# A change to a kernel

A Trainium2 kernel in raw Bass. Each change is traced through the code before it is run; then its result is given, and at the end why.

## The inputs

From the reference program:

~~~python
kernel_name = 'mk_flamingo_gated_d4_seqx_r8_de5c3e'
~~~

The reference program's inputs, by name, type and shape:

~~~text
x: float32 [32, 64, 256]
ctx_2048: float32 [32, 64, 256]
mask_BxSxS2_ff0: float32 [32, 64, 64]
g_xattn: float32 [4]
g_ffn: float32 [4]
L0_xattn_w: float32 [256]
L0_xattn_u: float32 [256]
L0_ffn_Wg: float32 [704, 256]
L0_ffn_Wu: float32 [704, 256]
L0_ffn_Wd: float32 [256, 704]
L0_ffn_Wr: float32 [8, 256]
L0_ffn_Ag: float32 [8, 16, 256]
L0_ffn_Bg: float32 [8, 704, 16]
L0_ffn_Au: float32 [8, 16, 256]
L0_ffn_Bu: float32 [8, 704, 16]
L0_ffn_Ad: float32 [8, 16, 704]
L0_ffn_Bd: float32 [8, 256, 16]
L1_ffn_w_gate_up: float32 [2048, 256]
L1_ffn_w_proj: float32 [256, 1024]
L2_xattn_wq: float32 [256, 256]
L2_xattn_bq: float32 [256]
L2_xattn_wk: float32 [256, 256]
L2_xattn_bk: float32 [256]
L2_xattn_wv: float32 [256, 256]
L2_xattn_bv: float32 [256]
L2_xattn_wo: float32 [256, 256]
L2_xattn_bo: float32 [256]
L2_ffn_gate_w: float32 [1024, 256]
L2_ffn_gate_b: float32 [1024]
L2_ffn_val_w: float32 [1024, 256]
L2_ffn_val_b: float32 [1024]
L2_ffn_out_w: float32 [256, 1024]
L2_ffn_out_b: float32 [256]
L3_xattn_Wq: float32 [64, 64]
L3_xattn_bq: float32 [64]
L3_xattn_Wk: float32 [64, 64]
L3_xattn_bk: float32 [64]
L3_xattn_Wv: float32 [64, 64]
L3_xattn_bv: float32 [64]
L3_xattn_Wo: float32 [64, 64]
L3_xattn_bo: float32 [64]
L3_ffn_W1: float32 [1024, 256]
L3_ffn_W2: float32 [256, 1024]
L3_ffn_W3: float32 [1024, 256]
~~~

## The kernel

This version passes the check below. Parts that the changes do not touch are left out, as marked.

~~~python
import concourse.bass as bass
from concourse import mybir
from contextlib import ExitStack
F32 = mybir.dt.float32
BF16 = mybir.dt.bfloat16
F16 = mybir.dt.float16
I32 = mybir.dt.int32
ACT = mybir.ActivationFunctionType
ALU = mybir.AluOpType
AX = mybir.AxisListType.X
P = 128
BATCH, SEQ, DIM = 32, 64, 256
# ... lines 13 to 29 left out
H3, D3 = 8, 8
PHASE = {n: i for i, n in enumerate(("wkv", "moe", "conv", "ternary", "attn2", "bit", "attn3", "had"))}
class Chain:
    def __init__(self, eng, sem):
        self.eng, self.sem, self.n, self.loop = eng, sem, 0, None
# ... lines 35 to 39 left out
        self.loop, self.before = (i, links), self.n
# ... lines 41 to 44 left out
def flamingo_kernel(nc, a, out):
    ctx = ExitStack()
    with ctx:
        def sb(name, shape, dt=F32):
            return ctx.enter_context(nc.sbuf_tensor("sb_" + name, shape, dt))
        def sem(name):
            return ctx.enter_context(nc.semaphore(name))
# ... lines 52 to 192 left out
        def wkv_scalar(act, link, ph):
            def block_(b):
# ... lines 195 to 198 left out
                for n, (buf, sign) in enumerate(((a_new, 1.0), (e_new, -1.0), (a_old, 1.0), (e_old, -1.0))):
# ... lines 200 to 306 left out
        PLACE0 = {mv_: k for k, mv_ in enumerate(ORDER0)}
# ... lines 308 to 320 left out
        def moe_tensor(pe, ph):
# ... lines 322 to 351 left out
            def block_(b, last):
# ... lines 353 to 358 left out
                for k, w in enumerate((agT, auT)):
# ... lines 360 to 430 left out
        def moe_vector(dve, link, ph):
            def wide(v):
                return v.unsqueeze(2).broadcast_to([P, BT, E0])
# ... lines 434 to 442 left out
            for b in range(BLOCKS):
# ... lines 444 to 454 left out
                d8 = down8.unsqueeze(1).broadcast_to([P, BT, E0])
# ... lines 456 to 467 left out
                nc.vector.tensor_copy(
                    hot_wide.rearrange("p k t (e r) -> p (k t) e r", e=E0),
                    hot.rearrange("p k t e -> p (k t) e").unsqueeze(3).broadcast_to([P, 4 * BT, E0, R0])
# ... lines 471 to 513 left out
        def conv_tensor(pe, ph):
# ... lines 515 to 522 left out
            def block_(b, last):
                pe.wait_ge(xg_ready, 2 * b + 2)
                for tap in range(TILES - 1, -1, -1):
                    l0 = PAD - 2 - 2 * tap
                    for g in range(G1):
                        rows = slice(SEQ * (g % 2), SEQ * (g % 2) + SEQ)
                        o = bank[4 + g // 2][rows, :].rearrange("p (b l) -> p b l", b=BB)[:, :, l0:SEQ]
# ... lines 530 to 570 left out
        def conv_vector(dve, link, ph):
            link(nc.vector.memset(xg[:, :, :, 0:PAD], 0.0))
            nc.vector.memset(xg[SEQ:P, :, :, W1 - 1:W1], 0.0).then_inc(pad_ready, 1)
            def twice(b):
                dve.wait_ge(xn_ready, BLOCKS * ph + b + 1)
                nc.vector.tensor_copy(
                    xn_twice.rearrange("p t g (w i) -> p (t g) w i", w=2),
                    xn[:, :, :].rearrange("p t (g i) -> p (t g) i", g=G1).unsqueeze(2).broadcast_to([P, BT * G1, 2, SEQ])
# ... lines 579 to 652 left out
        def ternary_signs(act):
            for n, dst in enumerate(tern_dsts):
# ... lines 655 to 695 left out
        def ternary_tensor(pe, ph):
            pe.wait_ge(tern_ready, 1)
            def gate_up(b, m):
                if m >= 2:
                    pe.wait_ge(t_h, MC * b + m - 1)
                for half in range(2):
                    for c in range(KC):
                        for n, xs in enumerate((x_hi, x_lo)):
                            ins = nc.tensor.matmul(bank[2 * (m % 2) + half],
                                                   wgu[:, c, half * FF1 + m * P:half * FF1 + (m + 1) * P], xs[:, c, :],
# ... lines 706 to 817 left out
        def had_butterflies(pool, link, ph):
            pool.wait_ge(w2_in, 16)
            pool.wait_ge(tern_ready, 1)
            for n in range(20):
# ... lines 822 to 827 left out
                src, dst = (w2n, w2b) if n // 2 % 2 == 0 else (w2b, w2n)
                def pairs(v):
                    return v.rearrange("p c (n two h) -> p (c n) two h", two=2, h=1 << n // 2)
                ins = nc.gpsimd.tensor_tensor(pairs(dst)[:, :, n % 2, :], pairs(src)[:, :, 0, :],
                                              pairs(src)[:, :, 1, :], (ALU.add, ALU.subtract)[n % 2])
# ... lines 833 to 846 left out
        def had_tensor(pe, ph):
            def gate_up(b, m):
                if m >= 2:
                    pe.wait_ge(f_h, MC * b + m - 1)
                for half, w in enumerate((w1T, w3T)):
                    for c in range(KC):
                        ins = nc.tensor.matmul(bank[2 * (m % 2) + half], w[:, c, m * P:(m + 1) * P], xT3[:, c, :],
# ... lines 854 to 930 left out
        hm2, hm3 = consts[:, 0:H2 // 2], consts[:, 8:8 + H3]
# ... lines 932 to 936 left out
        def quantise(link, src, mid, dst, factor, least, qs=qs, top=None):
            link(nc.vector.tensor_reduce(out=amax[:, :], in_=src, axis=AX, op=ALU.max, apply_absolute_value=True))
# ... lines 939 to 943 left out
            for t in range(BT):
                ins = nc.vector.tensor_scalar(mid[:, t, :], src[:, t, :], qr[:, t:t + 1], ROUND, ALU.mult, ALU.add)
# ... lines 946 to 1016 left out
        def attn2_sync(sp, ph):
# ... lines 1018 to 1020 left out
            for dst, n in ((bv_b, "bv2"), (bo_b, "bo2")):
                sp.dma_start(dst, a[n].rearrange("(o n) -> o n", o=1).broadcast_to([P, DIM])).then_inc(a2_in, 16)
# ... lines 1023 to 1025 left out
            for k, n in enumerate(("wq2", "wo2")):
                sp.dma_start(w_nat[:, k, :, :], a[n].rearrange("(c p) n -> p c n", p=P)).then_inc(a2_in, 16)
        def attn2_ctx(sp, ph):
            src = a["ctx_t"].rearrange("(c p) (b k) -> p c b k", p=P, k=SEQ)
            def load(b):
                for c in range(KC):
                    for w in range(2):
                        sp.dma_start(ctd_[:, c, :, w, :], src[:, c, bass.ds(b * BB, BB), :]).then_inc(ctd_in, 16)
# ... lines 1034 to 1074 left out
        def attn2_prep_scalar(act):
            act.wait_ge(w2_done, 1)
            for k, (dst, scl) in enumerate(((wqT2, sq_b), (woT2, so_b))):
# ... lines 1078 to 1080 left out
        def attn2_tensor(pe, ph):
            pe.wait_ge(a2_w_ready, 1)
            def turn_ints(src, i):
                for c in range(KC):
                    for t in range(BT):
                        ins = nc.tensor.transpose(bf_bank(i)[:, c * BTOK + t * P:c * BTOK + (t + 1) * P],
                                                  src[:, t, c * P:(c + 1) * P], ident_h[:, :])
# ... lines 1088 to 1104 left out
            def scores(b, t):
                if t >= 2:
                    pe.wait_ge(sc_read, BT * b + t - 1)
                for hf in range(2):
                    pe.wait_ge(km_ready, 2 * (BT * b + t) + hf + 1)
                    for k in range(2):
                        rows = slice(k * SEQ, (k + 1) * SEQ)
                        ins = nc.tensor.matmul(bank[2 * (t % 2) + hf][rows, :],
# ... lines 1113 to 1218 left out
        def attn2_gpsimd(pool, link, ph):
            pool.wait_ge(bo_ready, 1)
            with pool.Fori(0, BLOCKS) as b:
                pool.wait_ge(k2_ready, b + 1)
                for t in range(BT):
                    for hf in range(2):
                        if t > 0:
                            pool.wait_ge(scored, 2 * (BT * b + t - 1) + hf + 1)
                        for k in range(2):
                            keys = kT2[:, hf, t * P + k * SEQ:t * P + (k + 1) * SEQ]
                            ins = nc.gpsimd.tensor_tensor(km_[:, hf, k, :, :],
                                                          keys.unsqueeze(1).broadcast_to([P, 8, SEQ]),
                                                          hm2.unsqueeze(2).broadcast_to([P, 8, SEQ]), ALU.mult)
                        ins.then_inc(km_ready, 1)
                    if t == 1:
                        xs = x[:, bass.ds(BT * b, BT), :]
                        nc.gpsimd.tensor_tensor(xs, xs, bo_b.unsqueeze(1).broadcast_to([P, BT, DIM]),
                                                ALU.add).then_inc(bo_added, 1)
        def attn2_vector(dve, link, ph):
            dve.wait_ge(masks_in, 16)
            def first(b, t):
# ... lines 1240 to 1254 left out
                for hf in range(2):
                    s = sc[:, t % 2, 8 * hf:8 * hf + 8, :]
                    ins = nc.vector.scalar_tensor_tensor(
                        out=s, in0=bank[2 * (t % 2) + hf].rearrange("p (h k) -> p h k", h=8), scalar=D2 ** -0.5,
                        in1=mask[:, bass.ds(BT * b + t, 1), :].broadcast_to([P, 8, SEQ]), op0=ALU.mult, op1=ALU.add)
# ... lines 1260 to 1263 left out
                nc.vector.tensor_tensor(s, s, m2[:, 0, :].unsqueeze(2).broadcast_to([P, H2, SEQ]),
                                        ALU.subtract).then_inc(sc_shift, 1)
            def second(b, t):
# ... lines 1267 to 1269 left out
                nc.vector.tensor_tensor(
                    o_mid[:, t, :].rearrange("p (n w d) -> p n w d", w=2, d=D2),
                    o[:, :, 0:2 * D2].rearrange("p n (w d) -> p n w d", w=2),
                    m2[:, 1, :].rearrange("p (n w) -> p n w", w=2).unsqueeze(3).broadcast_to([P, H2 // 2, 2, D2]),
# ... lines 1274 to 1330 left out
        def bit_sync(sp):
            sp.wait_ge(tern_ready, 1)
            for k, (n, c) in enumerate((("gwT2", KC), ("vwT2", KC), ("owT2", MC))):
                sp.dma_start(raw[:, k * 2048:(k + 1) * 2048].rearrange("p (c n) -> p c n", c=c),
                             a[n].rearrange("(c p) n -> p c n", p=P)).then_inc(bit_raw_in, 16)
            for dst, n, w in ((gb_b[:, 0, :], "gb2", FF2), (gb_b[:, 1, :], "vb2", FF2), (ob_b, "ob2", DIM)):
                sp.dma_start(dst, a[n].rearrange("(o n) -> o n", o=1).broadcast_to([P, w])).then_inc(bit_b_in, 16)
# ... lines 1338 to 1468 left out
        def bit_gpsimd(pool, link, ph):
            pool.wait_ge(ob_ready, 1)
            with pool.Fori(0, BLOCKS) as b:
                for t in range(BT):
# ... lines 1473 to 1480 left out
                    if t == 0:
                        xs = x[:, bass.ds(BT * b, BT), :]
                        nc.gpsimd.tensor_tensor(xs, xs, ob_b.unsqueeze(1).broadcast_to([P, BT, DIM]),
                                                ALU.add).then_inc(ob_added, 1)
        def bit_vector(dve, link, ph):
            dve.wait_ge(bit_b_in, 48)
            nc.vector.tensor_scalar(ob_b, ob_b, gates[:, 6:7], None, ALU.mult).then_inc(ob_ready, 1)
            link(nc.vector.tensor_scalar(gam[:, 2:3], gam[:, 2:3], gates[:, 6:7], None, ALU.mult))
            def gate_value(b, t, before=None):
                for f in range(2):
                    n = 2 * t + f
                    if n >= 2:
                        dve.wait_ge(bh_ready, 8 * b + n - 1)
                    elif before is not None:
                        dve.wait_ge(bh_ready, 8 * before + n + 7)
                    dve.wait_ge(b_gv, 8 * b + n + 1)
                    for k, (dst, done) in enumerate(((bg, bg_ready), (bv, bv_ready))):
                        nc.vector.scalar_tensor_tensor(
                            out=dst[:, f, :], in0=bank[2 * (n % 3) + k], scalar=tok_scale[:, k, t:t + 1],
                            in1=gb_b[:, k, f * 512:(f + 1) * 512], op0=ALU.mult, op1=ALU.add).then_inc(done, 1)
            def to_ints(b, t):
                dve.wait_ge(bh_ready, 8 * b + 2 * t + 2)
                if t == 0:
                    dve.wait_ge(x_done, updated(ph, b))
                elif t >= 2:
                    dve.wait_ge(out_read, (BT - 1) * b + t - 1)
                h, j = bh[:, t % 2, :], slice(t % 2, t % 2 + 1)
                link(nc.vector.tensor_reduce(out=hmax[:, j], in_=h, axis=AX, op=ALU.max, apply_absolute_value=True))
                link(nc.vector.tensor_scalar(hmax[:, j], hmax[:, j], 1e-5, 1.0 / 127.0, ALU.max, ALU.mult))
                link(nc.vector.reciprocal(hrec[:, j], hmax[:, j]))
                link(nc.vector.tensor_scalar(hmax[:, j], hmax[:, j], gam[:, 2:3], None, ALU.mult))
                link(nc.vector.tensor_scalar(h, h, hrec[:, j], ROUND, ALU.mult, ALU.add))
                if t >= 2:
                    dve.wait_ge(bh_turned, BT * b + t - 1)
                nc.vector.tensor_scalar(bh_int[:, t % 2, :], h, -ROUND, 127.0, ALU.add, ALU.min).then_inc(bh_int_ready, 1)
            def finish(b, t):
                if t == 0:
                    dve.wait_ge(ob_added, b + 1)
                dve.wait_ge(b_out, BT * b + t + 1)
                xs = x[:, BT * b + t, :]
                nc.vector.scalar_tensor_tensor(
                    out=xs, in0=bank[7][:, (t % 2) * DIM:(t % 2 + 1) * DIM], scalar=hmax[:, t % 2:t % 2 + 1],
                    in1=xs, op0=ALU.mult, op1=ALU.add).then_inc(x_done if t == BT - 1 else out_read, 1)
            def ints(b):
                dve.wait_ge(xn_ready, BLOCKS * ph + b + 1)
                if not isinstance(b, int):
                    dve.wait_ge(b_turned, b)
                quantise(link, xn[:, :, :], b_mid, b_int, 1.0 / 127.0, 1e-5, top=True).then_inc(b_int_ready, 1)
                dve.wait_ge(b_int_ready, b + 1)
                for k in range(2):
                    link(nc.vector.tensor_scalar(tok_scale[:, k, :], qs[:, :], gam[:, k:k + 1], None, ALU.mult))
            def block_(b, last):
                for t in range(1, BT):
                    gate_value(b, t)
                    to_ints(b, t - 1)
                    if t > 1:
                        finish(b, t - 2)
                    if t == 1:
                        normalise(link, (b + 1) % BLOCKS)
                if not last:
                    ints(b + 1)
                to_ints(b, BT - 1)
                finish(b, BT - 2)
                if not last:
                    gate_value(b + 1, 0, before=b)
                finish(b, BT - 1)
            ints(0)
            gate_value(0, 0)
            with dve.Fori(0, BLOCKS - 1) as b:
                link.enter(b, BIT_LINKS + LN_LINKS)
                block_(b, False)
            link.leave(BLOCKS - 1)
            block_(BLOCKS - 1, True)
# ... lines 1554 to 1559 stand in the diff
        VROW = HALF * (VW3 + D3)
        bd, at = part(late, 5632, [P, 6, P])
        rope, at = part(late, at, [P, 4, C3])
        bv3, at = part(late, at, [P, P])
        b3, at = part(late, at, [P, 5])
        bo3g, at = part(late, at, [P, 1])
        assert at <= 8192, at
        qS, at = part(work, 0, [P, BT, H3, C3], BF16)
        rot3, at = part(work, at, [P, 2, C3])
        ra3, at = part(work, at, [P, C3])
        rb3, at = part(work, at, [P, C3])
        rest3, at = part(work, at, [P, 2, C3])
        parts3, at = part(work, at, [P, 3, 2, C3], BF16)
        pt3, at = part(work, at, [P, 2, 2, 2 * C3])
        mx3, at = part(work, at, [P, 2, 2, H3])
        mm3, at = part(work, at, [P, 2, 2, 2, 2, HALF], BF16)
        mT3, at = part(work, at, [4 * HALF, 2, C3], BF16)
        rc3, at = part(work, at, [P, 2, 4, HALF])
        KS_AT = 9 * 1024
        assert at <= KS_AT, at
        kS, at = part(work, KS_AT, [P, BT, H3, C3], BF16)
        assert at <= 13 * 1024, at
        vv0, at = part(shelf, 0, [P, 2, 4, VROW])
        oT3, at = part(shelf, at, [P, C3])
        on3, at = part(shelf, at, [P, 2, P])
        assert at <= 3360, at
        vv1, at = part(late, 0, [P, 2, 4, VROW])
        cs3, at = part(late, at, [P, BT, C3])
# ... lines 1588 to 1594 stand in the diff
        p3_q = sem("p3_q")
        p3_k = sem("p3_k")
        p3_v = sem("p3_v")
        misc_read = sem("misc_read")
        rot_ready = sem("rot_ready")
        parts_ready = sem("parts_ready")
        stack_in = sem("stack_in")
        mrow_in = (sem("mrow_in_low"), sem("mrow_in_high"))
        s1_done = sem("s1_done")
        mx_read = sem("mx_read")
        m_ready = sem("m_ready")
        m_turned = sem("m_turned")
        s2_done = sem("s2_done")
        exp3 = sem("exp3")
        pv3_done = sem("pv3_done")
        o_copied = sem("o_copied")
        o_turned = sem("o_turned")
        on_turned = sem("on_turned")
        out3_done = sem("out3_done")
        def attn3_sync(sp):
            sp.wait_ge(bd_zero, 1)
            for n in range(6):
                for k in range(2):
                    rows = slice(k * SEQ, (k + 1) * SEQ)
                    sp.dma_start(bd[rows, n, rows], a["w3T"][n, :, :]).then_inc(a3_in, 16)
            for k in range(2):
                sp.dma_start(b3[k * SEQ:(k + 1) * SEQ, :], a["b3"]).then_inc(a3_in, 16)
            sp.dma_start(rope, a["rope"]).then_inc(a3_in, 16)
            for k in range(2):
                sp.dma_start(bv3[:, k * SEQ:(k + 1) * SEQ],
                             a["bv3"].rearrange("(o n) -> o n", o=1).broadcast_to([P, SEQ])).then_inc(a3_in, 16)
        A3_DMAS = 17
        def attn3_consts(pool, link, ph):
            pool.wait_ge(x_done, updated(max(ph - 1, 0), 0))
            nc.gpsimd.memset(bd, 0.0).then_inc(bd_zero, 1)
            nc.gpsimd.memset(kS, 1.0).then_inc(vv_clear, 1)
            clear_values(link, 0).then_inc(vv_clear, 1)
        def clear_values(link, j):
            link(nc.gpsimd.memset(vv3[j], 0.0))
            sums = vv3[j].rearrange("p s g n -> p (s g) n")[:, :, 0:HALF * (VW3 + 1)]
            return nc.gpsimd.memset(sums.rearrange("p n (h c) -> p n h c", h=HALF)[:, :, :, HALF * D3], 1.0)
        STEPS3 = (0, 7, 2, 1, 3, 5, 4, 6)
        def has_step(n, step):
            if not isinstance(n, int):
                return True
            ahead = (2, None, 2, None, None, 1, 1, 0)[step]
            return n >= 1 if ahead is None else n + ahead < TILES
        START3 = 6
        def misc_before(n, step):
            place = STEPS3.index(step)
            if not isinstance(n, int):
                return 8 * n + START3 - 3 + place
            return START3 + sum(has_step(i, s) for i in range(n + 1) for p, s in enumerate(STEPS3) if (i, p) < (n, place))
        def stack_rows(k, rows):
            return slice(k * SEQ, k * SEQ + rows)
        def attn3_tensor(pe, ph):
            def project(m, t, step, used):
                if used is not None:
                    pe.wait_ge(misc_read, used)
                if step == 2:
                    for h in range(2):
                        ins = nc.tensor.matmul(bank[7][:, h * P:(h + 1) * P], cs3[:, t, h * P:(h + 1) * P],
                                               bd[:, 4, :], start=True, stop=True)
                    ins.then_inc(p3_v, 1)
                    return
                src = xn[:, t, :] if step == 0 else ctx_nat[:, m, :]
                for k in range(2):
                    ins = nc.tensor.matmul(bank[7][:, k * C3:(k + 1) * C3], bd[:, 2 * step + k, :], src,
                                           start=True, stop=True)
                ins.then_inc(p3_q if step == 0 else p3_k, 1)
            def largest(m, i, units):
                if units[0] == 0:
                    pe.wait_ge(stack_in, 16 * STACK_DMAS * (m + 1))
                for u in units:
                    k, tc, hp = u % 2, u // 2 % 2, u // 4
                    rows = stack_rows(k, MROW)
                    if u >= 2 or not isinstance(m, int) or m >= 1:
                        pe.wait_ge(mx_read, 16 * m + u - 1)
                    for h in range(2):
                        ins = nc.tensor.matmul(bank[u % 2][:, h * C3:(h + 1) * C3],
                                               qS[rows, i, 2 * hp + h, tc * P:(tc + 1) * P], kS[rows, i, 2 * hp + h, :],
                                               start=True, stop=True)
                    ins.then_inc(s1_done, 1)
            def turn_largest(m, half, used):
                pe.wait_ge(m_ready, 2 * m + half + 1)
                pe.wait_ge(misc_read, used)
                for tc in range(2):
                    ins = nc.tensor.transpose(bf_bank(7)[0:4 * HALF, tc * P:(tc + 1) * P],
                                              mm3[:, half, tc, :, :, :].rearrange("p k s h -> p (k s h)"), ident_h[:, :])
                ins.then_inc(m_turned, 1)
            def scores(n, i, h):
# ... lines 1686 to 1689 left out
                for sc_ in range(2):
                    for k in range(2):
                        rows = stack_rows(k, MROW + 2)
                        ins = nc.tensor.matmul(bank[2 + 2 * (h % 2) + k][:, sc_ * C3:(sc_ + 1) * C3],
                                               kS[rows, i, h, sc_ * P:(sc_ + 1) * P], qS[rows, i, h, :],
                                               start=True, stop=True)
                ins.then_inc(s2_done, 1)
            def weigh(n, j, h):
                pe.wait_ge(exp3, 8 * n + h + 1)
                if h == 0:
                    pe.wait_ge(misc_read, misc_before(n, 0))
                if h == 0 and (not isinstance(n, int) or n >= 1):
                    pe.wait_ge(o_copied, n)
                u, a_ = h // HALF, h % HALF
                for sc_ in range(2):
                    for k in range(2):
                        ins = nc.tensor.matmul(bank[6][k * SEQ:(k + 1) * SEQ, u * C3:(u + 1) * C3],
                                               vv3[j][:, sc_, 2 * k + u, a_ * VW3:(a_ + 1) * VW3],
                                               pt3[:, h % 2, k, sc_ * C3:(sc_ + 1) * C3],
                                               start=h == 0 and sc_ == 0, stop=h == H3 - 1 and sc_ == 1,
                                               skip_group_check=True)
                ins.then_inc(pv3_done, 1)
            def finish(n, step):
                if step == 1:
                    pe.wait_ge(o_copied, n)
                pe.wait_ge(misc_read, misc_before(n, step))
                if step == 1:
                    for tc in range(2):
                        for u in range(2):
                            c0 = u * C3 + tc * P
                            ins = nc.tensor.transpose(bank[7][:, (2 * tc + u) * P:(2 * tc + u + 1) * P],
                                                      osb3[:, c0:c0 + P], ident[:, :])
                    ins.then_inc(o_turned, 1)
                elif step == 3:
                    for tc in range(2):
                        ins = nc.tensor.transpose(bank[7][:, tc * P:(tc + 1) * P], on3[:, tc, :], ident[:, :])
                    ins.then_inc(on_turned, 1)
                else:
                    nc.tensor.matmul(bank[7][:, 0:C3], bd[:, 5, :], oT3, start=True, stop=True).then_inc(out3_done, 1)
            def small(n, b, t, step):
                used = misc_before(n, step)
                if step in (1, 3, 4):
                    finish(n, step)
                elif step == 5:
                    turn_largest(n + 1, 0, used)
                elif step == 7:
                    turn_largest(n, 1, used)
                elif step == 6:
                    if t == BT - 1:
                        pe.wait_ge(cs_ready, b + 2)
                    project(n + 1, (t + 1) % BT, 2, used)
                else:
                    if step == 0 and t == BT - 2:
                        pe.wait_ge(xn_ready, BLOCKS * ph + b + 2)
                    project(n + 2, (t + 2) % BT, step // 2, used)
            def tile_(b, t):
                n = BT * b + t
                for h in range(H3):
                    scores(n, t, h)
                    if has_step(n, STEPS3[h]):
                        small(n, b, t, STEPS3[h])
                    if h > 0:
                        weigh(n, t % 2, h - 1)
                    elif has_step(n, 1):
                        weigh(n - 1, (t + 1) % 2, H3 - 1)
                    if has_step(n, 5):
                        largest(n + 1, (t + 1) % BT, (2 * h, 2 * h + 1))
            pe.wait_ge(a3_in, 16 * A3_DMAS)
            pe.wait_ge(x_done, updated(ph, 0))
            pe.wait_ge(xn_ready, BLOCKS * ph + 1)
            pe.wait_ge(ctx_in, 16)
            project(0, 0, 0, None)
            project(0, 0, 1, 1)
            pe.wait_ge(cs_ready, 1)
# ... lines 1764 to 1771 stand in the diff
                for t in range(BT):
                    tile_(b, t)
            for t in range(BT):
                tile_(BLOCKS - 1, t)
            weigh(TILES - 1, 1, H3 - 1)
            for step in (1, 3, 4):
                finish(TILES, step)
        def attn3_scalar(act, link, ph):
            def largest(m, i, half, used):
                act.wait_ge(m_turned, 2 * m + half + 1)
                if not isinstance(m, int) or m >= 1:
                    act.wait_ge(mrow_in[half], 32 * m)
                nc.scalar.activation(mT3[:, half, :], bf_bank(7)[0:4 * HALF, 0:C3], ACT.Copy).then_inc(misc_read, 1)
                act.wait_ge(misc_read, used)
                for k in range(2):
                    act.dma_start(qS[k * SEQ + MROW:k * SEQ + MROW + 2, i, half * HALF:(half + 1) * HALF, :],
                                  mT3[2 * k * HALF:2 * (k + 1) * HALF, half, :]).then_inc(mrow_in[half], 16)
            def turned(m):
                act.wait_ge(on_turned, m + 1)
                if not isinstance(m, int) or m >= 1:
                    act.wait_ge(out3_done, m)
                nc.scalar.activation(oT3, bank[7][:, 0:C3], ACT.Copy).then_inc(misc_read, 1)
            def outputs(m):
                act.wait_ge(pv3_done, H3 * m + H3)
                if not isinstance(m, int) or m >= 1:
                    act.wait_ge(o_turned, m)
                nc.scalar.activation(osb3, bank[6], ACT.Copy).then_inc(o_copied, 1)
            def tile_(b, t):
                n = BT * b + t
                for h in range(H3):
                    act.wait_ge(s2_done, H3 * n + h + 1)
                    o = banks[:, 2 + 2 * (h % 2):4 + 2 * (h % 2), :]
                    nc.scalar.activation(pt3[:, h % 2, :, :], o, ACT.Exp).then_inc(exp3, 1)
                    if h == 0 and has_step(n, 1):
                        outputs(n - 1)
                    if h == STEPS3.index(7):
                        largest(n, t, 1, misc_before(n, 7) + 1)
                    if h == STEPS3.index(3) and has_step(n, 3):
                        turned(n - 1)
                    if h == STEPS3.index(5) and has_step(n, 5):
                        largest(n + 1, (t + 1) % BT, 0, misc_before(n, 5) + 1)
            largest(0, 0, 0, START3)
            for t in range(BT):
                tile_(0, t)
            with act.Fori(1, BLOCKS - 1) as b:
                for t in range(BT):
                    tile_(b, t)
            for t in range(BT):
# ... lines 1820 to 1835 stand in the diff
                    stack(n + 2, (t + 2) % BT)
            sp.wait_ge(vv_clear, 1)
            stack(0, 0)
            stack(1, 1)
            for t in range(BT):
                tile_(0, t)
            with sp.Fori(1, BLOCKS - 1) as b:
                for t in range(BT):
                    tile_(b, t)
            for t in range(BT):
                tile_(BLOCKS - 1, t)
# ... lines 1847 to 1853 stand in the diff
                    p = [parts3[:, s, z, :] for s in range(3)]
                    link(nc.gpsimd.tensor_tensor(p[0], rot3[:, z, :], one, ALU.mult))
                    link(nc.gpsimd.tensor_tensor(rest3[:, z, :], rot3[:, z, :], p[0], ALU.subtract))
                    link(nc.gpsimd.tensor_tensor(p[1], rest3[:, z, :], one, ALU.mult))
                    nc.gpsimd.tensor_tensor(p[2], rest3[:, z, :], p[1], ALU.subtract).then_inc(parts_ready, 1)
            def contexts(b):
                nc.gpsimd.tensor_tensor(cs3, ctx_nat[:, bass.ds(BT * b, BT), :],
                                        ones[:, 0:1].unsqueeze(2).broadcast_to([P, BT, C3]), ALU.mult).then_inc(cs_ready, 1)
            def tile_(b, t):
                n = BT * b + t
                if has_step(n, 0):
                    split(n + 2)
                if t == BT - 2 and has_step(n, 0):
                    pool.wait_ge(p3_v, BT * b + BT)
                    contexts(b + 1)
            pool.wait_ge(x_done, updated(ph, 0))
            pool.wait_ge(ctx_in, 16)
            contexts(0)
            split(0)
            split(1)
            clear_values(link, 1).then_inc(vv_clear, 1)
            for t in range(BT):
                tile_(0, t)
            with pool.Fori(1, BLOCKS - 1) as b:
                link.enter(b - 1, 6 * BT)
                for t in range(BT):
                    tile_(b, t)
            link.leave(BLOCKS - 2)
            for t in range(BT):
                tile_(BLOCKS - 1, t)
        def attn3_vector(dve, link, ph):
            dve.wait_ge(a3_in, 16 * A3_DMAS)
            dve.wait_ge(vv_clear, 2)
            link(nc.vector.tensor_scalar(bo3g, b3[:, 4:5], gates[:, 3:4], None, ALU.mult))
            def rotate(m, step, ready):
                dve.wait_ge(ready, m + 1)
                if step == 0 and (not isinstance(m, int) or m >= 1):
                    dve.wait_ge(parts_ready, 2 * m)
                for k, tmp in enumerate((ra3, rb3)):
                    ins = nc.vector.scalar_tensor_tensor(out=tmp, in0=bank[7][:, k * C3:(k + 1) * C3],
                                                         scalar=b3[:, 2 * step + k:2 * step + k + 1],
                                                         in1=rope[:, 2 * step + k, :], op0=ALU.add, op1=ALU.mult)
                link(ins)
                dve.nop().then_inc(misc_read, 1)
                nc.vector.tensor_tensor(rot3[:, step, :], ra3, rb3, ALU.add).then_inc(rot_ready, 1)
                dve.wait_ge(rot_ready, 2 * m + step + 1)
            def values(m, j):
                dve.wait_ge(p3_v, m + 1)
                v = vv3[j].rearrange("p s g (h c) -> p s g h c", h=HALF)
                for h in range(2):
                    ins = nc.vector.tensor_tensor(
                        v[:, h, :, :, 0:D3], bank[7][:, h * P:(h + 1) * P].rearrange("p (g h c) -> p g h c", g=4, h=HALF),
                        bv3.rearrange("p (g h c) -> p g h c", g=4, h=HALF), ALU.add)
                ins.then_inc(misc_read, 1)
            def largest(m, units):
                for u in units:
                    k, tc, hp = u % 2, u // 2 % 2, u // 4
                    dve.wait_ge(s1_done, 16 * m + u + 1)
                    nc.vector.tensor_reduce(out=mx3[:, tc, k, 2 * hp:2 * hp + 2],
                                            in_=bank[u % 2].rearrange("p (h s) -> p h s", h=2), axis=AX,
                                            op=ALU.max).then_inc(mx_read, 1)
            def split_largest(m, half):
                dve.wait_ge(mx_read, 16 * m + 8 * half + 8)
                if not isinstance(m, int) or m >= 1:
                    dve.wait_ge(m_turned, 2 * m + half - 1)
                mx, mm = mx3[:, :, :, half * HALF:(half + 1) * HALF], mm3[:, half, :, :, :, :]
                link(nc.vector.tensor_scalar(mm[:, :, :, 0, :], mx, -1.0, None, ALU.mult))
                nc.vector.scalar_tensor_tensor(out=mm[:, :, :, 1, :], in0=mx, scalar=-1.0, in1=mm[:, :, :, 0, :],
                                               op0=ALU.mult, op1=ALU.subtract).then_inc(m_ready, 1)
                dve.wait_ge(m_ready, 2 * m + half + 1)
            def divide(m):
                dve.wait_ge(o_turned, m + 1)
                if not isinstance(m, int) or m >= 1:
                    dve.wait_ge(on_turned, m)
                o = bank[7][:, :].rearrange("p (t g c) -> p t g c", t=2, g=4)
                link(nc.vector.reciprocal(rc3, o[:, :, :, HALF * D3:HALF * (D3 + 1)]))
                for tc in range(2):
                    for u in range(2):
                        own = slice(2 * u, 2 * u + 2)
                        ins = nc.vector.tensor_tensor(
                            on3[:, tc, :].rearrange("p (k u h c) -> p u k h c", k=2, u=2, h=HALF)[:, u, :, :, :],
                            o[:, tc, own, 0:HALF * D3].rearrange("p k (h c) -> p k h c", h=HALF),
                            rc3[:, tc, own, :].unsqueeze(3).broadcast_to([P, 2, HALF, D3]), ALU.mult)
                ins.then_inc(misc_read, 1)
            def update(m, used, done):
                dve.wait_ge(out3_done, m + 1)
                xs = x[:, m, :]
                nc.vector.scalar_tensor_tensor(out=xs, in0=bank[7][:, 0:C3], scalar=gates[:, 3:4], in1=xs,
                                               op0=ALU.mult, op1=ALU.add).then_inc(misc_read, 1)
                dve.wait_ge(misc_read, used + 1)
                ins = nc.vector.tensor_scalar(xs, xs, bo3g[:, 0:1], None, ALU.add)
                if done:
                    ins.then_inc(x_done, 1)
                else:
                    link(ins)
            def tile_(b, t):
                n = BT * b + t
                for h in range(H3):
                    step = STEPS3[h]
                    if has_step(n, step):
                        if step in (0, 2):
                            rotate(n + 2, step // 2, (p3_q, p3_k)[step // 2])
                        elif step == 1:
                            divide(n - 1)
                        elif step == 4:
                            update(n - 1, misc_before(n, 4), t == 0)
                        elif step == 6:
                            if isinstance(n, int) and n == 0:
                                dve.wait_ge(vv_clear, 3)
                            values(n + 1, (t + 1) % 2)
                    if has_step(n, 5):
                        largest(n + 1, (2 * h, 2 * h + 1))
                        if h % HALF == HALF - 1:
                            split_largest(n + 1, h // HALF)
                    if t == 1 and h in (1, 3, 5):
                        if h == 1:
                            dve.wait_ge(p3_q, BT * b + BT)
                        normalise(link, (b + 1) % BLOCKS, h // 2)
            rotate(0, 0, p3_q)
            rotate(0, 1, p3_k)
# ... lines 1974 to 1982 stand in the diff
                link.enter(b - 1, 6 * BT - 1 + LN_LINKS)
                for t in range(BT):
                    tile_(b, t)
            link.leave(BLOCKS - 2)
            for t in range(BT):
                tile_(BLOCKS - 1, t)
            divide(TILES - 1)
            update(TILES - 1, misc_before(TILES, 4), True)
        block = ctx.enter_context(nc.Block())
        @block.sync
        def _(sp):
            sp.dma_start(wu[:, :, :], a["wu"]).then_inc(wu_in, 16)
            x_dram = a["x"].rearrange("(t p) d -> p t d", p=P)
            sp.dma_start(x[:, 0:BT, :], x_dram[:, 0:BT, :]).then_inc(x_in, 16)
            sp.dma_start(consts[:, :], a["consts"]).then_inc(consts_in, 16)
            for i, n in enumerate(("g_xattn", "g_ffn")):
                g = a[n].rearrange("(o n) -> o n", o=1).broadcast_to([P, 4])
                sp.dma_start(gates[:, 4 * i:4 * i + 4], g).then_inc(gates_in, 16)
            wkv_first(sp)
            sp.dma_start(x[:, BT:TILES, :], x_dram[:, BT:TILES, :]).then_inc(x_rest_in, 16)
            moe_weights(sp)
            sp.dma_start(ctx_nat[:, :, :], a["ctx"].rearrange("(t p) d -> p t d", p=P)).then_inc(ctx_in, 16)
            ternary_sync(sp)
            had_first(sp)
            sp.dma_start(mask[:, :, :], a["mask"].rearrange("(t p) k -> p t k", p=P)).then_inc(masks_in, 16)
            wkv_sync(sp, PHASE["wkv"])
            bit_sync(sp)
            attn2_sync(sp, PHASE["attn2"])
            sp.wait_ge(bit_w_ready, 3)
            had_sync(sp)
            attn2_ctx(sp, PHASE["attn2"])
            attn3_sync(sp)
            attn3_dmas(sp, PHASE["attn3"])
            sp.wait_ge(x_done, updated(len(PHASE), 0))
            sp.dma_start(out.rearrange("(t p) d -> p t d", p=P), x[:, :, :]).then_inc(out_sent, 16)
            sp.wait_ge(out_sent, 16)
        @block.tensor
        def _(pe):
            pe.wait_ge(consts_ready, 1)
            wkv_tensor(pe, PHASE["wkv"])
            moe_tensor(pe, PHASE["moe"])
            conv_tensor(pe, PHASE["conv"])
            ternary_tensor(pe, PHASE["ternary"])
            attn2_prep_tensor(pe, PHASE["attn2"])
            attn2_tensor(pe, PHASE["attn2"])
            bit_tensor(pe, PHASE["bit"])
            attn3_tensor(pe, PHASE["attn3"])
            had_tensor(pe, PHASE["had"])
        @block.scalar
        def _(act):
            link = Chain(act, act_step)
            act.wait_ge(gates_in, 32)
            nc.scalar.activation(gates[:, :], gates[:, :], ACT.Tanh).then_inc(gates_ready, 1)
            wkv_scalar(act, link, PHASE["wkv"])
            moe_scalar(act, link, PHASE["moe"])
            conv_scalar(act, link, PHASE["conv"])
            ternary_scalar(act, link, PHASE["ternary"])
            attn2_prep_scalar(act)
            attn2_scalar(act, link, PHASE["attn2"])
            bit_scalar(act, link, PHASE["bit"])
            attn3_scalar(act, link, PHASE["attn3"])
            had_scalar(act, link, PHASE["had"])
        @block.gpsimd
        def _(pool):
            link = Chain(pool, pool_step)
            link(nc.gpsimd.memset(ident[:, :], 0.0))
            link(nc.gpsimd.memset(ones[:, :], 1.0))
            link(nc.gpsimd.affine_select(out=ident[:, :], in_=ident[:, :], compare_op=ALU.not_equal, fill=1.0,
                                         base=0, pattern=[[-1, P]], channel_multiplier=1))
# ... lines 2052 to 2080 left out
def layouts(inputs):
    import numpy as np
    def rows(v):
# ... lines 2084 to 2086 left out
    order = np.arange(H3 * D3).reshape(H3, D3).T.reshape(-1)
    swap = np.arange(H3 * D3).reshape(H3, 2, D3 // 2)[:, ::-1].reshape(-1)[order]
    def rotary():
        freq = 1.0 / 10000.0 ** (np.arange(0, D3, 2, dtype=np.float32) / np.float32(D3))
        place = np.arange(P) % SEQ // H3
        angle = np.tile(freq, 2)[place].astype(np.float32)[:, None] * np.arange(DIM, dtype=np.float32)[None]
        cos, sin = np.cos(angle.astype(np.float64)), np.sin(angle.astype(np.float64))
        sin = np.where((place < D3 // 2)[:, None], -sin, sin)
        return np.stack([cos * D3 ** -0.5, sin * D3 ** -0.5, cos, sin], 1).astype(np.float32)
    def head_masks():
# ... lines 2097 to 2099 left out
        m[p, 8 + p % SEQ // D3] = 1
# ... lines 2101 to 2103 left out
    d = {
        "x": rows(i["x"].reshape(TOK, DIM)),
        "ctx_t": rows(i["ctx_2048"].reshape(TOK, DIM).T),
        "ctx": rows(i["ctx_2048"].reshape(TOK, DIM)),
        "wgT0": rows(i["L0_ffn_Wg"].T), "wuT0": rows(i["L0_ffn_Wu"].T), "wdT0": rows(i["L0_ffn_Wd"].T),
        "wrT0": rows(i["L0_ffn_Wr"].T),
        "agT0": rows(i["L0_ffn_Ag"].reshape(ER, DIM).T), "auT0": rows(i["L0_ffn_Au"].reshape(ER, DIM).T),
        "adT0": rows(i["L0_ffn_Ad"].reshape(ER, FF0).T),
        "bg0": rows(i["L0_ffn_Bg"].transpose(0, 2, 1).reshape(ER, FF0)),
        "bu0": rows(i["L0_ffn_Bu"].transpose(0, 2, 1).reshape(ER, FF0)),
        "bd0": rows(i["L0_ffn_Bd"].transpose(0, 2, 1).reshape(ER, DIM)),
        "wguT1": rows(i["L1_ffn_w_gate_up"].T), "wpT1": rows(i["L1_ffn_w_proj"].T),
        "w1T3": rows(i["L3_ffn_W1"].T), "w3T3": rows(i["L3_ffn_W3"].T), "w2_3": i["L3_ffn_W2"],
        "consts": head_masks(), "mask": rows(i["mask_BxSxS2_ff0"].reshape(TOK, SEQ)),
        "wq2": i["L2_xattn_wq"], "wo2": i["L2_xattn_wo"],
        "wkT2": rows(i["L2_xattn_wk"].T), "wvT2": rows(i["L2_xattn_wv"].T),
        "bv2": i["L2_xattn_bv"], "bo2": i["L2_xattn_bo"],
        "bk2": rows(columns(i["L2_xattn_bk"])), "bq2": rows(columns(i["L2_xattn_bq"])),
        "gwT2": rows(i["L2_ffn_gate_w"].T), "vwT2": rows(i["L2_ffn_val_w"].T), "owT2": rows(i["L2_ffn_out_w"].T),
        "gb2": i["L2_ffn_gate_b"], "vb2": i["L2_ffn_val_b"], "ob2": i["L2_ffn_out_b"],
        "w3T": rows(np.stack([i["L3_xattn_Wq"][order].T, i["L3_xattn_Wq"][swap].T, i["L3_xattn_Wk"][order].T,
                              i["L3_xattn_Wk"][swap].T, i["L3_xattn_Wv"].T, i["L3_xattn_Wo"].T])),
        "b3": rows(np.stack([i["L3_xattn_bq"][order], i["L3_xattn_bq"][swap], i["L3_xattn_bk"][order],
# ... lines 2127 to 2129 left out
        "wu": rows(np.stack([columns(i["L0_xattn_w"]), columns(i["L0_xattn_u"])], 1)),
    }
    return d
def kernel(**inputs):
# ... lines 2134 to 2137 left out
    aps = {n: nc.dram_tensor(n, v.shape, mybir.dt.from_np(v.dtype), kind="ExternalInput").ap()
           for n, v in arrays.items()}
    out = nc.dram_tensor("out", (TOK, DIM), F32, kind="ExternalOutput").ap()
# ... lines 2141 to 2143 left out
~~~

## The check

Each version is built for the chip and then run in the instruction-level simulator with its race detector on. The run must end, and the outputs must be finite and agree with the reference within bounds. A version can fail by a data race, a semaphore race, a deadlock, NaN or inf, wrong values, a read of memory that it has not written, or a refusal by the build. The simulator fills memory that was never written with NaN and refuses most reads of bytes that still belong to an earlier tile.

## Change 1, to the kernel above

~~~diff
--- before.py
+++ after.py
@@ -1554,6 +1554,7 @@
         BIT_LINKS = 26
         C3 = DIM
         PAIRS3 = ((0, 0), (0, 1), (0, 2), (1, 0), (1, 1), (2, 0))
+        RUNS3 = ((0, 3, 0), (3, 2, 1), (5, 1, 2))
         MROW = len(PAIRS3) * D3
         HALF = H3 // 2
         VW3 = SEQ
@@ -1588,7 +1589,9 @@
         osb3, at = part(late, at, [P, 2 * C3])
         assert at <= 5632, at
         vv3 = (vv0, vv1)
+        scratch = nc.dram_tensor("scratch", (2, len(PAIRS3), 2, D3, H3, C3), BF16, kind="Internal").ap()
         a3_in = sem("a3_in")
+        parts_out = sem("parts_out")
         bd_zero = sem("bd_zero")
         vv_clear = sem("vv_clear")
         cs_ready = sem("cs_ready")
@@ -1764,8 +1767,9 @@
             project(0, 0, 2, 2)
             project(1, 1, 0, 3)
             project(1, 1, 1, 4)
-            largest(0, 0, range(16))
+            largest(0, 0, range(8))
             turn_largest(0, 0, 5)
+            largest(0, 0, range(8, 16))
             for t in range(BT):
                 tile_(0, t)
             with pe.Fori(1, BLOCKS - 1) as b:
@@ -1820,16 +1824,19 @@
                 tile_(BLOCKS - 1, t)
             outputs(TILES - 1)
             turned(TILES - 1)
-        STACK_DMAS = 4 * len(PAIRS3)
+        STACK_DMAS = 4
         def attn3_dmas(sp, ph):
             def stack(m, i):
                 for z, stacks in enumerate((qS, kS)):
                     sp.wait_ge(parts_ready, 2 * m + z + 1)
+                    for c0, n, s in RUNS3:
+                        src = parts3[:, s:s + 1, 0, :] if z == 0 else parts3[:, 0:n, 1, :]
+                        sp.dma_start(scratch[z, c0:c0 + n].rearrange("c k d h t -> (k d h) c t"),
+                                     src.broadcast_to([P, n, C3])).then_inc(parts_out, 16)
+                    sp.wait_ge(parts_out, 96 * m + 48 * z + 48)
                     for k in range(2):
-                        for c, parts in enumerate(PAIRS3):
-                            rows = slice(k * SEQ + c * D3, k * SEQ + (c + 1) * D3)
-                            sp.dma_start(stacks[rows, i, :, :],
-                                         parts3[k * SEQ:(k + 1) * SEQ, parts[z], z, :]).then_inc(stack_in, 16)
+                        sp.dma_start(stacks[k * SEQ:k * SEQ + MROW, i, :, :],
+                                     scratch[z, :, k].rearrange("c d h t -> c d (h t)")).then_inc(stack_in, 16)
             def tile_(b, t):
                 n = BT * b + t
                 if has_step(n, 0):
@@ -1847,7 +1854,7 @@
         def attn3_gpsimd(pool, link, ph):
             def split(m):
                 if not isinstance(m, int) or m >= 1:
-                    pool.wait_ge(stack_in, 16 * STACK_DMAS * m)
+                    pool.wait_ge(parts_out, 96 * m)
                 one = ones[:, 0:1].broadcast_to([P, C3])
                 for z in range(2):
                     pool.wait_ge(rot_ready, 2 * m + z + 1)
@@ -1974,9 +1981,9 @@
             values(0, 0)
             rotate(1, 0, p3_q)
             rotate(1, 1, p3_k)
-            largest(0, range(16))
-            split_largest(0, 0)
-            split_largest(0, 1)
+            for half in range(2):
+                largest(0, range(8 * half, 8 * half + 8))
+                split_largest(0, half)
             for t in range(BT):
                 tile_(0, t)
             with dve.Fori(1, BLOCKS - 1) as b:
~~~

### Trace

1. The diff, in order.
- `RUNS3` is added: three runs (first row group, count, part).
- `scratch` is added: Internal DRAM, BF16, shape (2, 6, 2, 8, 8, 256), one copy per z and no index for the tile. Semaphore `parts_out` is added.
- PE prologue: `largest(0, 0, ...)` is cut into units 0..7 and 8..15 around `turn_largest(0, 0, 5)`. It touches banks 0, 1 and 7.
- `STACK_DMAS` goes from 24 to 4.
- `stack`: three DMAs `parts3` to `scratch[z]` on `parts_out`, a wait, then two DMAs `scratch[z]` to `qS`/`kS` on `stack_in`, for each z.
- `split`: the Pool wait on `stack_in` becomes `parts_out` at 96 * m.
- DVE prologue: `largest` and `split_largest` alternate by half.

2. Do the runs name the same parts as `PAIRS3`? The first members are 0,0,0,1,1,2. Runs (0,3,0), (3,2,1), (5,1,2) at z = 0 broadcast part s over n groups, giving 0,0,0,1,1,2. The second members are 0,1,2,0,1,0, and at z = 1 `parts3[:, 0:n, 1, :]` gives 0..2, 0..1, 0. The values match.

3. Layout. In `scratch[z]`, t has step 1, h 256, d 2048, k 16384, c 32768. `"c k d h t -> (k d h) c t"` folds k, d, h into 128 rows of step 256, so the destination is [128, n, 256] and the source is the same shape. The read `scratch[z, :, k]` as [6, 8, 2048] goes to `stacks[k*64 : k*64+48, i]`, which is [48, 8, 256]. Both hold 98304 elements in the order c, d, h, t. The replaced DMAs also paired unequal shapes ([8, 8, 256] with [64, 256]). A step-0 source is allowed; the Trainium skill's DMA page says a source may repeat. No dtype changes, so the SP queue is legal.

4. Rows 48 and 49 of each half still come from the ACT DMAs into `qS` and the memset of `kS`. `MROW` is 48, so the new reads stop short of them. `sp.wait_ge(vv_clear, 1)` still precedes `stack(0, 0)`. Nothing unwritten is read.

5. Is `scratch` written before it is read? `sp.wait_ge(parts_out, 96 * m + 48 * z + 48)` wants 48 at m = 0, z = 0; 96 at z = 1; 144 at m = 1, z = 0. Each z adds 3 * 16 = 48 and SP itself waits before going on, so only the intended increments can meet each value.

6. Is `parts3` overwritten early? `split(m)` waits for 96 * m, meaning every DMA that reads `parts3` for tile m-1 has landed. `parts_out` cannot pass 96 * m before `split(m)` produces new parts. That reuse holds.

7. PE and DVE prologue. PE runs units 0..7, then waits for `m_ready` 1. DVE runs units 0..7, reaching `mx_read` 8, and `split_largest(0, 0)` wants 8 and gives `m_ready` 1. `misc_read` 5 is met by rotate, rotate, values, rotate, rotate. ACT copies bank 7 on `m_turned` 1. Units 8..15 follow with `mx_read` 7 and up. There is no cycle, and the number of links is unchanged.

8. The removed wait. `pool.wait_ge(stack_in, 16 * STACK_DMAS * m)` held back `parts_ready` for tile m until every stack DMA of tile m-1 had landed. Through it, SP could not begin the DMAs of tile m earlier. Does anything replace it for `scratch`, which has one copy per z?

9. By hand at the start. `stack(0, 0)` z = 0: three writes to `scratch[0]`, wait 48, two reads of `scratch[0]`. Then z = 1: writes to `scratch[1]`, wait 96, two reads of `scratch[1]`. `stack(1, 1)` z = 0 then waits for `parts_ready` 3 and writes `scratch[0]`. Nowhere does SP wait on `stack_in`.

10. Does `parts_ready` 3 imply `stack_in` 32? It comes from `split(1)`, which needs `parts_out` 96 and `rot_ready` 3. The latter comes from `rotate(1, 0, p3_q)`, fed by PE's `project(1, 1, 0, 3)`. On PE that stands before `largest(0, 0, range(8))`, which holds the `stack_in` wait; on DVE, `rotate(1, 0)` stands before `largest(0, ...)`. So no semaphore chain orders the reads of `scratch[0]` for tile 0 before its rewriting for tile 1. The same holds for `scratch[1]`: `rotate(1, 1)` also precedes `largest(0)`.

11. Middle trip, tile n. `project(n + 2, ..., 0)` is issued at h = 0, before `largest(n + 1)` with units (0, 1) waits for `stack_in` 64 * (n + 2). DVE likewise rotates first. The z = 0 rewrite for n + 2 is again unordered with the reads for n + 1. At z = 1 the rotation is at h = 2, after DVE has consumed `s1_done` from units that follow the `stack_in` wait, so that half is ordered there. The last rewriting, for tile TILES - 1, repeats the z = 0 case.

12. Could the queue order close it? All these DMAs are on SP. The Trainium skill's DMA page says a later descriptor's completion on one engine's queue implies earlier ones finished reading, and that a semaphore increment lands after that engine's earlier writes. Between the reads of `scratch[0]` and its rewrite, SP waits for the z = 1 writes, whose 128-row patterns give k = 16 and so cover the reads' engines. The chip may thus keep the bytes intact. The same page nevertheless says that placing dependent DMAs on one queue is no substitute for the completion semaphore. A detector that follows semaphores sees a read and a write of DRAM with no edge.

13. `stack_in` itself. PE waits for 64 for tile 0, but the z = 0 reads of tile 1 (32 more) can be issued before all four DMAs of tile 0 are known to have landed. The count could mix by semaphores alone. Those reads come after the writes of step 9, so this hazard is met later. `qS` slots are distinct for neighbouring tiles.

14. Forecast. Values, shapes and waits for `parts3` hold, and no deadlock was found. The weak point is the rewriting of `scratch[0]` by `stack(1, 1)` while the `stack(0, 0)` reads have no awaited completion; the mixed `stack_in` count ranks second. The run most likely stops on a DRAM data race. A pass remains possible if the simulator credits the SP queue's order.

Verdict before the run: it fails with a data race (chance of passing: 36 in 100).

### Result

The version failed with a semaphore race.

~~~text
SemaphoreRace: SP (I-176) increments semaphore 239:stack_in from 64 to 80 and is not ordered after PE (I-2241)'s wait for it >= 64, which can be met by SP (I-162) (incremented it to 16), SP (I-163) (incremented it to 32), SP (I-169) (incremented it to 48), SP (I-170) (incremented it to 64) and also by SP (I-163) (incremented it to 32), SP (I-169) (incremented it to 48), SP (I-170) (incremented it to 64) and this update: on hardware the wait may pass after either.
~~~

## Trying a fix

Step 13 found it: PE's wait for 64 is tile 0's, and I-176's step from 64 to 80 is tile 1's first read of `scratch[0]`. SP must await `stack_in` 64 * m before `stack(m)`; placed first, the wait also orders the rewrites of steps 10 and 11.

~~~diff
--- before.py
+++ after.py
@@ -1828,4 +1828,6 @@
         def attn3_dmas(sp, ph):
             def stack(m, i):
+                if not isinstance(m, int) or m >= 1:
+                    sp.wait_ge(stack_in, 16 * STACK_DMAS * m)
                 for z, stacks in enumerate((qS, kS)):
                     sp.wait_ge(parts_ready, 2 * m + z + 1)
~~~

Every `stack_in` increment of tile m now comes after the 4 * m increments that PE's wait for tile m-1 counts, and every rewrite of `scratch` comes after its earlier reads landed. The wait needs only DMAs already issued, so it adds no cycle. `parts_out` and the `parts3` reuse keep their order. The remaining risk is a fault that the message hid, in the new DRAM patterns or a left-out line. Chance of passing: 88 in 100.

The patched version passed the check.

The run confirms that SP's added wait removes the semaphore race; on a chip the patched version was not run. It cures the fault and keeps the whole change, Pool's earlier `split(m)` included. It gives up the overlap of tile m's scratch writes with the stack reads of tile m-1. The run does not show whether the wait would do as well just before the z = 0 reads. The printed lines show no second place to mend.

## Why change 1 failed

An increment that a wait did not count is safe when it is ordered after that wait, or after the increments that the wait counted. The next tile's first stack read had neither order.

Before the change, Pool's wait on `stack_in` in `split(m)` gave the second order: it held back `parts_ready`, and through it SP. The new wait on `parts_out` counts only the scratch writes.

On a chip the case is unclear. The Trainium skill's DMA page warns that two DMAs in flight on one semaphore can let a wait pass early. It also says that a semaphore increment lands after every earlier write of its SDMA engine. SP waits for tile 1's first scratch writes before it issues the next stack read, and if those 128-row writes use k = 16, tile 0's stack writes have landed by then. This argues against an early pass there; it was not run.

The trace in hindsight. Step 13 reached the real pair with "The count could mix by semaphores alone", but set it aside as "met later", and step 14 ranked it second. It assumed that the check would stop first at the rewriting of `scratch[0]`. The run reported no such data race, although SP issues that rewriting before tile 1's z = 0 reads; queue order is the likely reason, which the message does not state.

Step 12 already held the grounds for that: the z = 1 writes, awaited at 96, follow the `scratch[0]` reads on the same rings, and within one ring a later write comes after an earlier read, given that k = 16 covers the reads' engines.

Step 8 asked of the removed wait only what guarded `scratch`. The wait named `stack_in`, so PE's wait on that count was the first thing to retest. Steps 9 and 10 held the needed facts: SP never waited on `stack_in`, and for `parts_ready` 3 `split(1)` needed only `parts_out` 96 and `rot_ready` 3.

Step 11 called the z = 1 rewrite ordered through PE's `stack_in` wait. That does not follow from the count: the z = 0 reads of tile n + 2 can be issued before that wait is met, so by the count alone they can help to fill it in place of a z = 1 read of tile n + 1.

The patched version also removes the trace's first suspicion, since SP's added wait finishes the scratch reads of one tile before it issues the next tile's scratch writes.

To carry over. When a change replaces a wait on a cumulative DMA semaphore by a wait on another one, check every remaining wait on the old semaphore: each increment that such a wait does not count must be ordered after that wait, or after the increments that it counts.
